# Graph network with relational and mean-aggregation layers over an edge list

A Trainium2 kernel in raw Bass, and a series of changes to it. Each change is traced through the code, then its result is given.

The kernel runs a stack of graph layers over 6250 nodes and 106250 edges, in 13 chunks of 512 nodes. In a relational layer Pool gathers source rows, Vector makes one-hot keys, Tensor sums rows by window and relation and applies the relation weights, and Scalar and Vector evacuate and accumulate. While those layers run, spare slots fill a dense adjacency in DRAM from one-hot products (`hots`, `fill`), which a mean layer later streams back in 196 tiles and multiplies with the node rows. Each engine has its own instruction stream, and hand-written semaphores with cumulative counts order every buffer, several counts starting from a small offset. The PSUM bank `AGG` is shared by window counting, fills and back-transposes, and the bank `IOTA` doubles as `OWN`.

## The inputs

The reference program's inputs, by name, type and shape:

~~~text
x: float32 [6250, 128]
src: int32 [106250]
dst: int32 [106250]
edge_type_8: int32 [106250]
edge_weight: float32 [106250]
L0_gnn_coef1: float32 [8, 4]
L0_gnn_bases1: float32 [4, 128, 128]
L0_gnn_loopw1: float32 [128, 128]
L0_gnn_bias1: float32 [128]
L0_gnn_coef2: float32 [8, 4]
L0_gnn_bases2: float32 [4, 128, 128]
L0_gnn_loopw2: float32 [128, 128]
L0_gnn_bias2: float32 [128]
L0_gnn_coef3: float32 [8, 4]
L0_gnn_bases3: float32 [4, 128, 128]
L0_gnn_loopw3: float32 [128, 128]
L0_gnn_bias3: float32 [128]
L1_gnn_W: float32 [128, 256]
L1_gnn_b: float32 [128]
L2_gnn_w1: float32 [8, 128, 128]
L2_gnn_sl1: float32 [128, 128]
L2_gnn_b1: float32 [128]
L2_gnn_w2: float32 [8, 128, 128]
L2_gnn_sl2: float32 [128, 128]
L2_gnn_b2: float32 [128]
L3_gnn_W: float32 [128, 256]
L3_gnn_b: float32 [128]
~~~

## The kernel

This version passes the check below. Parts that the changes do not touch are left out, as marked.

~~~python
import concourse.bass as bass
from concourse import mybir
from contextlib import ExitStack
F32 = mybir.dt.float32
BF16 = mybir.dt.bfloat16
I32 = mybir.dt.int32
ALU = mybir.AluOpType
ACT = mybir.ActivationFunctionType
AX = mybir.AxisListType
DVE = mybir.EngineType.DVE
SP = mybir.EngineType.SP
D = 128
N_NODES = 6250
N_EDGES = 106250
N_RELS = 8
N_BASES = 4
WIN = 16
KEYS = WIN * N_RELS
HALF = 8
RING = 2 * HALF
BLOCKS = 8
BLOCK = 104
TILES = BLOCKS * BLOCK
TURNS = TILES // RING
QUAD = 4
QUADS = TURNS // QUAD
CHUNK = 512
SUB = CHUNK // D
CHUNKS = -(-N_NODES // CHUNK)
NP = CHUNKS * CHUNK
LAST = N_NODES - (CHUNKS - 1) * CHUNK
LAG = 4
SHORT_LAG = 2
PARTS = 3
MAX_PASSES = -(-N_NODES // WIN)
FAR = 100000.0
EPS = 1e-5
BLOCKS_OF = NP // D
assert LAST <= D
SPAN = 4
OCTS = D // SPAN
LOWS = -(-N_NODES // OCTS)
COLS = OCTS * LOWS
PER_OCT = 2675
OCT_SHIFT = 19
assert all(n * PER_OCT >> OCT_SHIFT == n // LOWS for n in range(N_NODES))
WINDOWS = NP // SPAN
LANES = WINDOWS // D
STEP = 16
STEPS = TILES * D // STEP
STEP_COLS = STEPS // D
REACH = D // STEP
MAX_SLICES = STEPS // REACH
FILLS = WINDOWS // 2
HALVES = FILLS // 4
LIST_ROUNDS = 12
ROUND_GROUPS = [(t, first, min(first + 4, LANES)) for t in (1, 0, 2) for first in range(0, LANES, 4)]
assert len(ROUND_GROUPS) == LIST_ROUNDS
DST_BLOCKS = -(-N_NODES // D)
PIECE = 448
RANGES = [(0, 4), (4, 8), (8, 12), (12, 14)]
PIECES = RANGES[-1][1]
WIDE = 4 * PIECE
assert PIECES * PIECE == COLS == DST_BLOCKS * D
A_TILES = len(RANGES) * DST_BLOCKS
A_BUFS = 4
assert A_TILES % A_BUFS == 0
RANGE_CHUNKS = [[c for c in range(CHUNKS) if a * PIECE < min((c + 1) * CHUNK, COLS) <= b * PIECE] for a, b in RANGES]
STEP_AT = {(r + 1, 4 + 10 * n): c + 1 for r, chunks in enumerate(RANGE_CHUNKS) for n, c in enumerate(chunks)}
NATURAL = KEYS + LOWS
REL, MEAN = "relational", "mean"
LAYERS = [
# ... lines 73 to 80 left out
REL_BEFORE = [sum(x["kind"] == REL for x in LAYERS[:n]) for n in range(len(LAYERS) + 1)]
MEAN_BEFORE = [sum(x["kind"] == MEAN for x in LAYERS[:n]) for n in range(len(LAYERS) + 1)]
NORM_BEFORE = [sum(x["norm"] for x in LAYERS[:n]) for n in range(len(LAYERS) + 1)]
KEPT_BEFORE = [sum(not x["norm"] for x in LAYERS[:n]) for n in range(len(LAYERS) + 1)]
def stored(l):
    return LAYERS[l]["kind"] == MEAN or not LAYERS[l]["norm"]
# ... lines 87 to 125 left out
def is_chunk(c):
    return type(c) is not int or 0 <= c < CHUNKS
def range_of(c):
    return [c in chunks for chunks in RANGE_CHUNKS].index(True)
def blocks_of(c):
    return -(-LAST // D) if type(c) is int and c == CHUNKS - 1 else SUB
def held(c):
    return bass.ds(c * CHUNK, blocks_of(c) * D)
def cols(c):
    return bass.ds(c * CHUNK, CHUNK)
def build(nc, x, x_cols, src, src_cols, dst, dst_next, step_first, etype, edge_rows, coefs, bases, loops, rel_ws, mean_ws,
          biases, mean_biases, out):
    with ExitStack() as ctx:
        def sb(name, shape, dt=F32):
            return ctx.enter_context(nc.sbuf_tensor(name, shape, dt))
        def bank(name):
            return ctx.enter_context(nc.psum_tensor(name, [128, 512], F32))
        def sem(name):
            return ctx.enter_context(nc.semaphore(name))
        tables = [nc.dram_tensor(f"h_table{n}", (NP, D), F32, kind="Internal").ap() for n in range(2)]
        adjacency = [nc.dram_tensor(name, (NP * COLS,), F32, kind="Internal").ap()
# ... lines 147 to 156 left out
        a_in = [bulk[:, n * WIDE:(n + 1) * WIDE] for n in range(A_BUFS)]
        a_sum = bulk[:, A_BUFS * WIDE:(A_BUFS + 1) * WIDE]
        landed_f = scratch.rearrange("p (g t e) -> p g t e", t=3, e=D)
        landed_i = scratch.bitcast(I32).rearrange("p (g t e) -> p g t e", t=3, e=D)
        low_hots = [scratch[:, f * 2 * LOWS:(f + 1) * 2 * LOWS].rearrange("p (w n) -> p w n", w=2) for f in range(4)]
        row_hots = [scratch[:, 8 * LOWS + f * 2 * D:8 * LOWS + (f + 1) * 2 * D].rearrange("p (w n) -> p w n", w=2) for f in range(4)]
        staged = [scratch[:, 8 * LOWS + 8 * D + s * 4 * LOWS:8 * LOWS + 8 * D + (s + 1) * 4 * LOWS] for s in range(2)]
        dst_i, type_i, next_i = (scratch[0:BLOCK, n * BLOCKS * D:(n + 1) * BLOCKS * D].bitcast(I32)
                                 .rearrange("p (c e) -> p c e", e=D) for n in range(3))
        lane_hot = scratch[:, 0:STEP_COLS * D // 2].bitcast(BF16).rearrange("p (c n) -> p c n", n=D)
        group_hot = scratch[:, STEP_COLS * D // 2:STEP_COLS * (D + 14) // 2].bitcast(BF16).rearrange("p (c n) -> p c n", n=14)
        srcT_i = sb("srcT_i", [D, TILES + RING], I32)
        low = sb("low", [BLOCK, BLOCKS])
# ... lines 170 to 233 left out
        SUM = [bank("sum0"), bank("sum1")]
        MSG = [bank("msg0"), bank("msg1")]
        LIN = [bank("lin0"), bank("lin1")]
        IOTA = bank("iota_ps")
        AGG = bank("agg")
        DENSE = [SUM[0], SUM[1], MSG[0], MSG[1]]
        OWN = IOTA
# ... lines 241 to 258 left out
        lanes_set = sem("lanes_set")
        pass_opened = sem("pass_opened")
        steps_in = sem("steps_in")
        steps_marked, steps_counted, counts_set, counts_summed, need_set, need_turned = (
            sem("steps_marked"), sem("steps_counted"), sem("counts_set"), sem("counts_summed"), sem("need_set"), sem("need_turned"))
        slices_set, at_set = sem("slices_set"), sem("at_set")
        at_step = sem("at_step")
        lists_in, list_step, keys_ready, list_turned, list_kept = (
            sem("lists_in"), sem("list_step"), sem("keys_ready"), sem("list_turned"), sem("list_kept"))
        hots_made, filled, fill_kept = sem("hots_made"), sem("filled"), sem("fill_kept")
        a_out = [sem(f"a_out{s}") for s in range(2)]
        a_landed = [sem(f"a_landed{n}") for n in range(A_BUFS)]
        a_multiplied, a_counted, range_kept = sem("a_multiplied"), sem("a_counted"), sem("range_kept")
# ... lines 272 to 287 left out
        X_LOADS = ((0, 3), (3, 6), (6, 9), (9, CHUNKS))
        def dma_before(l, j):
            return sum(stored(n) for n in range(l)) * len(range(j, CHUNKS, 2))
        OPENED = 16
        GATHER_PASS = 16 * TURNS
        def count(P, p, layers_before, i):
            return P * (layers_before * TURNS) + p * TURNS + i
        rows_from = [x] + [tables[(l - 1) % 2] for l in range(1, len(LAYERS))]
        def gathers(s):
            return GATHER_PASS - 16 * QUADS if s == RING - 1 else GATHER_PASS
        def apart(eng):
            eng.sem_inc(waits_passed, 1)
        def store(eng, l, c, j):
            eng.wait_ge(rows_ready, c + (l * CHUNKS + 5))
            if 1 < l < len(LAYERS) - 1 and type(c) is int and c == CHUNKS - 1:
                eng.dma_start(tables[l % 2][c * CHUNK:c * CHUNK + D, :], rows[:, j, 0, :]).then_inc(rows_dma[j], 16)
            elif l < len(LAYERS) - 1:
                eng.dma_start(tables[l % 2][cols(c), :].rearrange("(k p) d -> p k d", p=D),
                              rows[:, j, :, :]).then_inc(rows_dma[j], 16)
            elif type(c) is int and c == CHUNKS - 1:
                eng.dma_start(out[c * CHUNK:N_NODES, :], rows[0:LAST, j, 0, :]).then_inc(rows_dma[j], 16)
            else:
                eng.dma_start(out[cols(c), :].rearrange("(k p) d -> p k d", p=D),
                              rows[:, j, :, :]).then_inc(rows_dma[j], 16)
        def slices_of(eng):
            eng.wait_ge(slices_set, 1)
            return eng.value_load(slices[0:1, 1:2], min_val=0, max_val=MAX_SLICES - 1)
        @block.sync
        def _(sp):
# ... lines 317 to 325 left out
            P = sp.value_load(passes[0:1, 0:1], min_val=1, max_val=MAX_PASSES)
            def lend(l, n, p):
                K = P * (REL_BEFORE[l] * QUADS) + p * QUADS + n
# ... lines 329 to 354 left out
            def load_adjacency(matrix, B, pass_of):
# ... lines 356 to 359 left out
                T = sp.snap(pass_of * A_TILES)
# ... lines 361 to 379 left out
                def restored():
                    if m == 0:
                        sp.wait_ge(list_turned, (more_slices + 2) * LIST_ROUNDS)
                        apart(sp)
# ... lines 384 to 390 left out
        def _(pool):
# ... lines 392 to 394 left out
            nc.gpsimd.iota(iota[:, 0:KEYS].rearrange("p (r v) -> p r v", v=WIN), [[1, N_RELS], [N_RELS, WIN]],
                           base=0, channel_multiplier=0, allow_small_or_imprecise_dtypes=True).then_inc(consts_set, 1)
            nc.gpsimd.iota(iota[:, KEYS:NATURAL], [[1, LOWS]], base=0, channel_multiplier=0,
                           allow_small_or_imprecise_dtypes=True).then_inc(consts_set, 1)
            nc.gpsimd.iota(iota[:, NATURAL:NATURAL + D], [[1, D]], base=0, channel_multiplier=0,
                           allow_small_or_imprecise_dtypes=True).then_inc(consts_set, 1)
            pool.wait_ge(consts_set, 6)
            nc.gpsimd.affine_select(out=ident[:, :], in_=ident[:, :], compare_op=ALU.not_equal, fill=1.0, base=0,
                                    pattern=[[-1, 128]], channel_multiplier=1).then_inc(consts_set, 1)
            nc.gpsimd.iota(tile_i[:, :], [[BLOCK, BLOCKS]], base=0, channel_multiplier=1).then_inc(consts_set, 1)
            nc.gpsimd.iota(chunk_end[:, :], [[CHUNK, CHUNKS]], base=CHUNK, channel_multiplier=0,
                           allow_small_or_imprecise_dtypes=True).then_inc(consts_set, 1)
            nc.gpsimd.memset(round_end[:, 0:1], 0).then_inc(consts_set, 1)
            nc.gpsimd.iota(lane[:, :], [[0, 1]], base=0, channel_multiplier=1,
                           allow_small_or_imprecise_dtypes=True).then_inc(lanes_set, 1)
            nc.gpsimd.iota(window_key[:, :], [[D * D, LANES]], base=0, channel_multiplier=D,
                           allow_small_or_imprecise_dtypes=True).then_inc(lanes_set, 1)
            pool.wait_ge(src_in, 16)
            pool.wait_ge(passes_set, 1)
            P = pool.value_load(passes[0:1, 0:1], min_val=1, max_val=MAX_PASSES)
            more = pool.value_load(passes[0:1, 1:2], min_val=0, max_val=MAX_PASSES - 1)
            def gather_lists():
                for g in range(LANES):
                    nc.gpsimd.indirect_dma_start(
                        out=landed_f[:, g, :, :].rearrange("p t e -> p (t e)"), out_offset=None, in_=edge_rows,
                        in_offset=bass.IndirectOffsetOnAxis(ap=at_i[:, g:g + 1], axis=0)).then_inc(lists_in, 16)
# ... lines 421 to 430 left out
                pool.wait_ge(a_counted, pool.snap(passed * A_TILES + 4))
                apart(pool)
                gather_lists()
                pool.wait_ge(keys_ready, pool.snap(n + 1))
                apart(pool)
                pool.inc_swdge_sem([lists_in], [16 * LANES], mode="sub")
            for l, layer in enumerate(LAYERS):
                r = REL_BEFORE[l]
                if layer["kind"] == MEAN:
                    m = layer["mean"]
                    if m == 0:
                        more_slices = slices_of(pool)
                    first = pool.snap((more_slices + 1) * m)
                    def restored():
                        if m == 0:
                            gather_again(more_slices + 1, more_slices + 1, more_slices)
# ... lines 447 to 476 left out
        def _(act):
# ... lines 478 to 502 left out
            def keep_x(stage, c, bank):
                act.wait_ge(back_turned, c + (stage * CHUNKS + 5))
                act.activation(xT[:, held(c)], bank[:, 0:blocks_of(c) * D], ACT.Copy).then_inc(x_kept, 1)
            def start_acc(layer, c, j):
                act.wait_ge(acc_lin, c + (REL_BEFORE[LAYERS.index(layer)] * CHUNKS + 1))
                at = cols(c) if layer is LAYERS[0] else held(c)
                act.activation(acc[:, at], LIN[j % 2][:, 0:at.size], ACT.Identity,
                               bias=bias[:, layer["lin"]:layer["lin"] + 1]).then_inc(acc_set, 1)
# ... lines 511 to 529 left out
            def build_again(B):
                with act.Fori(0, HALVES) as at:
                    H = act.snap(B * HALVES + at)
                    for f in range(4):
                        keep_fill(adjacency[2], H, at, f)
            act.wait_ge(passes_set, 1)
            act.wait_ge(round_ends_set, 1)
            P = act.value_load(passes[0:1, 0:1], min_val=1, max_val=MAX_PASSES)
            more = act.value_load(passes[0:1, 1:2], min_val=0, max_val=MAX_PASSES - 1)
            more_slices = None
            for l, layer in enumerate(LAYERS):
                rel = layer["kind"] == REL
                r = REL_BEFORE[l]
                if rel:
# ... lines 544 to 556 left out
                    def evacuate(i, k):
                        for h in range(2):
                            evacuate_half(h, k)
                    def evacuate_filling(i, k):
                        m, part_of = layer["fills"]
                        for h in range(2):
                            at = act.snap(i * 2 + (part_of * 2 * TURNS + h))
                            H = act.snap(at + (more_slices + 1) * HALVES) if m else at
# ... lines 565 to 572 left out
                    def again(p):
                        keep_lists(act.snap(first + p + 1))
                        build_again(act.snap(first + p + 1))
                    def restored():
                        if m == 0:
                            keep_lists(act.snap(more_slices + 1))
                    extra_slices(act, more_slices, again, restored)
                def buffer_free(c, j, n):
                    act.wait_ge(rows_dma[j], n * 16 + (16 * dma_before(l, j) + 16))
                if not layer["norm"]:
                    def rows_out(c, j, n, end):
                        if is_chunk(c - 1):
                            act.wait_ge(y_ready, c + r * CHUNKS)
                            apart(act)
                            act.activation(hT[:, held(c - 1)], y[:, 1 - j, 0:blocks_of(c - 1) * D], ACT.Copy).then_inc(y_kept, 1)
                            act.wait_ge(turned, c + (l * CHUNKS + 2))
                            buffer_free(c - 1, 1 - j, n if j else n - 1)
                            held_by = blocks_of(c - 1)
                            act.activation(rows[:, 1 - j, 0:held_by, :].rearrange("p k d -> p (k d)"), LIN[1 - j][:, 0:held_by * D],
                                           ACT.Copy).then_inc(rows_ready, 1)
                        if is_chunk(c - 2):
                            store(act, l, c - 2, j)
# ... lines 595 to 600 left out
                def deviate(c, j):
                    act.wait_ge(var_ready, c + (n_norm * CHUNKS + 1))
                    act.activation(std[:, j, :], mv[:, j, :, 1], ACT.Sqrt, bias=eps[:, 0:1]).then_inc(std_ready, 1)
                def normalise(c, j):
                    act.wait_ge(rstd_done, c + (n_norm * CHUNKS + 1))
                    act.wait_ge(rows_dma[j], c // 2 * 16 + (16 * dma_before(l, j) + 16))
                    act.wait_ge(back_turned, n_norm * CHUNKS + 4 if last_layer else c + (n_norm * CHUNKS + 3))
                    for s in range(blocks_of(c)):
                        ins = act.activation(rows[:, j, s, :], y[:, j, s * D:(s + 1) * D], ACT.Identity,
                                             bias=shift[:, j, s:s + 1], scale=rstd[:, j, s:s + 1])
                    ins.then_inc(rows_ready, 1)
                def keep_own(c, j):
                    act.wait_ge(turned, c + (l * CHUNKS + 3))
                    act.wait_ge(rows_ready, c + (l * CHUNKS + 3))
                    act.activation(y[:, j, 0:blocks_of(c) * D], OWN[:, 0:blocks_of(c) * D], ACT.Copy).then_inc(own_kept, 1)
                def norm_step(c, j, n, end):
                    if not rel and is_chunk(c - 1):
                        keep_own(c - 1, 1 - j)
                    if is_chunk(c - 2):
                        deviate(c - 2, j)
                    if is_chunk(c - 3):
                        if not rel:
                            store(act, l, c - 3, 1 - j)
                        else:
                            act.wait_ge(rows_ready, c + (l * CHUNKS + 2))
                            held_by = blocks_of(c - 3)
                            act.activation(hT[:, held(c - 3)], rows[:, 1 - j, 0:held_by, :].rearrange("p k d -> p (k d)"),
                                           ACT.Copy).then_inc(x_rows_kept, 1)
                        if not last_layer:
                            keep_x(n_norm, c - 3, AGG)
                    if not rel and is_chunk(c - 2):
                        normalise(c - 2, j)
                if rel:
                    edge_passes(act, P, more, r, evacuate)
# ... lines 635 to 639 left out
        def _(pe):
# ... lines 641 to 656 left out
            nc.tensor.matmul(LIN[0][0:1, 0:BLOCK], span[:, :], ident[0:BLOCK, 0:BLOCK],
                             start=True, stop=True).then_inc(turned_in, 1)
            pe.wait_ge(key_set, 1)
            for b in range(2):
                for c in range(4):
                    last = nc.tensor.transpose(SUM[b][:, c * BLOCK:(c + 1) * BLOCK], type_f[:, 4 * b + c, :],
                                               ident[0:BLOCK, 0:BLOCK])
                last.then_inc(turned_in, 1)
            pe.wait_ge(passes_set, 1)
            pe.wait_ge(weights_in, 16 * 4)
            nc.tensor.matmul(AGG[:, 0:3 * N_RELS * N_BASES], ones[0:1, :], coef_row[:, :],
                             start=True, stop=True).then_inc(turned_in, 1)
            def back(layer, c, j, end):
                n = NORM_BEFORE[LAYERS.index(layer)]
                pe.wait_ge(rows_ready, c + (LAYERS.index(layer) * CHUNKS + 5))
                pe.wait_ge(x_kept, c + (n * CHUNKS + 2))
                if layer["kind"] == REL:
# ... lines 674 to 676 left out
                    apart(pe)
                for s in range(blocks_of(c)):
                    last = nc.tensor.transpose(AGG[:, s * D:(s + 1) * D], rows[:, j, s, :], ident[:, :])
                last.then_inc(back_turned, 1)
                if layer["kind"] == REL:
                    pe.wait_ge(x_kept, c + (n * CHUNKS + 3))
                    apart(pe)
            def own(layer, c, j):
                r = REL_BEFORE[LAYERS.index(layer)]
                pe.wait_ge(acc_set, c + (r * CHUNKS + 1))
                at = cols(c) if layer is LAYERS[0] else held(c)
                nc.tensor.matmul(LIN[j % 2][:, 0:at.size], loop_w[:, layer["lin"], :],
                                 nodes[layer["src"]][:, at], start=True, stop=True).then_inc(acc_lin, 1)
            def turn_lists(n):
                pe.wait_ge(keys_ready, n + 1)
                apart(pe)
                for turn_of, (t, first, end) in enumerate(ROUND_GROUPS):
                    if turn_of >= 4:
                        pe.wait_ge(list_kept, n * LIST_ROUNDS + (turn_of - 3))
                        apart(pe)
                    for g in range(first, end):
                        last = nc.tensor.transpose(DENSE[turn_of % 4][:, (g - first) * D:(g - first + 1) * D],
                                                   landed_f[:, g, t, :], ident[:, :])
                    last.then_inc(list_turned, 1)
            def fill(H, f):
                pe.wait_ge(hots_made, H * 4 + (f + 1))
                apart(pe)
                pe.wait_ge(fill_kept, H * 4 + (f + 1))
                apart(pe)
                for w in range(2):
                    last = nc.tensor.matmul(AGG[:, w * LOWS:(w + 1) * LOWS], row_hots[f][:, w, :], low_hots[f][:, w, :],
                                            start=True, stop=True)
                last.then_inc(filled, 1)
            def build_again(B):
                with pe.Fori(0, HALVES) as at:
                    H = pe.snap(B * HALVES + at)
                    for f in range(4):
                        fill(H, f)
            def multiply(pass_of, m, between=None):
                T = pe.snap(pass_of * A_TILES)
                banks = pe.snap(pass_of * PIECES)
                for r, (a, b) in enumerate(RANGES):
                    for n in range(DST_BLOCKS):
                        t = r * DST_BLOCKS + n
                        if n == 0:
                            if r:
                                turn_degrees(pass_of, m, r - 1, between)
                        pe.wait_ge(a_landed[t % A_BUFS], pe.snap(pass_of * (16 * A_TILES // A_BUFS) + (16 * (t // A_BUFS) + 16)))
                        apart(pe)
                        for s in range(b - a):
                            if n == 0:
                                pe.wait_ge(range_kept, banks + (RANGES[r - 1][0] + s + 2 if r else 1))
                                apart(pe)
                            last = nc.tensor.matmul(DENSE[s][:, 0:PIECE], x_rows[:, n, :], a_in[t % A_BUFS][:, s * PIECE:(s + 1) * PIECE],
                                                    start=(n == 0), stop=(n == DST_BLOCKS - 1))
                        last.then_inc(a_multiplied, 1)
                        if between and (r, n) in STEP_AT:
                            between(STEP_AT[r, n])
                turn_degrees(pass_of, m, len(RANGES) - 1, between)
# ... lines 736 to 753 left out
            P = pe.value_load(passes[0:1, 0:1], min_val=1, max_val=MAX_PASSES)
            more = pe.value_load(passes[0:1, 1:2], min_val=0, max_val=MAX_PASSES - 1)
            more_slices = None
            for l, layer in enumerate(LAYERS):
                rel = layer["kind"] == REL
                r = REL_BEFORE[l]
                if rel:
# ... lines 761 to 766 left out
                    else:
                        pe.wait_ge(rows_ready, 4 + CHUNKS * l)
                        if layer["src"] == "x":
                            pe.wait_ge(x_kept, 2 + CHUNKS * NORM_BEFORE[l])
# ... lines 771 to 776 left out
                    if layer["lin"] < 3:
                        W = mix_w
                        pe.wait_ge(part, layer["lin"] + 1)
                    else:
                        W = rel_w[:, layer["lin"] - 3, :, :]
                    def opened(p):
                        pe.wait_ge(pass_opened, P * r + p + 1)
                        apart(pe)
                    def messages_filling(i, k):
                        m, part_of = layer["fills"]
                        at = pe.snap(i * 2 + part_of * 2 * TURNS)
                        first = pe.snap(at + (more_slices + 1) * HALVES) if m else at
                        def between(h, f):
                            fill(first + h, f)
                        messages(i, k, between)
                    def messages(i, k, between=None):
                        gathers_there = pe.snap((i * 3 + 2) // QUAD * 16 + (gathers(RING - 1) * r + 16))
                        lent_there = pe.snap((k + 1) // QUAD * 16 + 1)
                        for h in range(2):
                            for q in (2 * h, 2 * h + 1):
                                pe.wait_ge(onehot_ready[q], k + 1)
                                pe.wait_ge(evacuated[(q + 2) % 4], k + 1)
                                for t in range(4):
                                    if 4 * q + t < RING - 1:
                                        pe.wait_ge(gathered[4 * q + t], i * 16 + (GATHER_PASS * r + 16))
                                    else:
                                        pe.wait_ge(gathered[4 * q + t], gathers_there)
                                        pe.wait_ge(lent_placed, lent_there)
                                    last = nc.tensor.matmul(SUM[q % 2][:, t * KEYS:(t + 1) * KEYS], rows_in[:, 4 * q + t, :],
                                                            onehot[:, 4 * q + t, :], start=True, stop=True)
                                last.then_inc(summed[q], 1)
                                if between:
                                    between(h, q % 2)
                            for q in (2 * h, 2 * h + 1):
                                pe.wait_ge(evacuated[q], k + 1 + h)
                            pe.wait_ge(added, k * RING + HALF * h + HALF)
                            for n in range(N_RELS):
                                if between and n == N_RELS // 2:
                                    between(h, 2)
                                last = nc.tensor.matmul(MSG[h][:, 0:HALF * WIN], W[:, n, :],
                                                        sums[:, h, n, :, :].rearrange("p t v -> p (t v)"),
                                                        start=(n == 0), stop=(n == N_RELS - 1))
                            last.then_inc(messaged[h], 1)
                            if between:
                                between(h, 3)
                else:
                    pe.wait_ge(x_kept, 2 + CHUNKS * NORM_BEFORE[l])
                    pe.wait_ge(rows_ready, 4 + CHUNKS * l)
                    pe.wait_ge(x_rows_kept, 2 + CHUNKS * (layer["mean"] + 1))
                    pe.wait_ge(folded, 3)
                    m = layer["mean"]
                    if m == 0:
                        more_slices = slices_of(pe)
                    first = pe.snap((more_slices + 1) * m)
                def mix_sums(c, j):
# ... lines 832 to 836 left out
                    for s in range(blocks_of(c)):
# ... lines 838 to 841 left out
                        last = nc.tensor.matmul(LIN[j][:, s * D:(s + 1) * D], acc[:, at:at + D], mean_wT[:, m, 1, :],
                                                start=True, stop=True)
                    last.then_inc(turned, 1)
                def turn(c, j):
                    pe.wait_ge(y_ready, c + (r * CHUNKS + 1))
                    pe.wait_ge(rows_ready, c + (l * CHUNKS + 3))
                    for s in range(blocks_of(c)):
                        last = nc.tensor.transpose(LIN[j][:, s * D:(s + 1) * D], y[:, j, s * D:(s + 1) * D], ident[:, :])
                    last.then_inc(turned, 1)
                def mark_steps():
                    pe.wait_ge(steps_marked, 1)
                    for c in range(STEP_COLS):
                        nc.tensor.matmul(AGG[:, 0:LANES], lane_hot[:, c, :], group_hot[:, c, 0:LANES],
                                         start=(c == 0), stop=(c == STEP_COLS - 1))
                    nc.tensor.matmul(AGG[:, 32:33], ones[0:BLOCK, :], unsorted[:, :], start=True, stop=True).then_inc(steps_counted, 1)
                    pe.wait_ge(counts_set, 1)
                    nc.tensor.matmul(AGG[:, 64:64 + LANES], above[:, :], counts[:, :], start=True, stop=True)
                    nc.tensor.matmul(AGG[:, 96:96 + LANES], ones[:, :], counts[:, :], start=True, stop=True).then_inc(counts_summed, 1)
                    pe.wait_ge(need_set, 1)
                    nc.tensor.matmul(AGG[0:1, 128:256], need[:, :], ident[:, :], start=True, stop=True).then_inc(need_turned, 1)
                def rel_step(c, j, n, end):
                    if is_chunk(c - 1):
# ... lines 864 to 868 left out
                def mean_step(c):
                    if is_chunk(c - 1):
                        mix_sums(c - 1, (c - 1) % 2)
                    if l < len(LAYERS) - 1 and is_chunk(c - 3):
                        back(layer, c - 3, (c - 3) % 2, None)
                if rel:
                    edge_passes(pe, P, more, r, messages, opened)
                    opened(more)
                    edge_chunks(nc, pe, P, more, r, messages_filling if layer["fills"] else messages, round_end, rel_step,
                                CHUNKS + 3 if layer["norm"] else CHUNKS + 1, LAG if layer["norm"] else SHORT_LAG)
                else:
                    def again(p):
                        turn_lists(pe.snap(first + p + 1))
                        build_again(pe.snap(first + p + 1))
                        multiply(pe.snap(first + p), m)
                    def restored():
                        if m == 0:
                            turn_lists(pe.snap(more_slices + 1))
                    extra_slices(pe, more_slices, again, restored)
                    multiply(pe.snap(first + more_slices), m, mean_step)
# ... lines 889 to 891 left out
        def _(dve):
            steps_done = [0]
            def link(ins):
                steps_done[0] += 1
                ins.then_inc(dve_step, 1)
                dve.wait_ge(dve_step, steps_done[0])
# ... lines 898 to 910 left out
            link(nc.vector.tensor_reduce(span[:, :], high[:, :], AX.X, ALU.max))
            nc.vector.tensor_scalar(low[:, :], low[:, :], float(NP - WIN), None, ALU.min).then_inc(low_set, 1)
            dve.wait_ge(low_set, 1)
            for c in range(BLOCKS):
# ... lines 915 to 947 left out
            P = dve.value_load(passes[0:1, 0:1], min_val=1, max_val=MAX_PASSES)
            more = dve.value_load(passes[0:1, 1:2], min_val=0, max_val=MAX_PASSES - 1)
            more_slices = None
            for l, layer in enumerate(LAYERS):
# ... lines 952 to 1018 left out
                    nc.vector.tensor_tensor(lane_hot, IOTA[:, NATURAL:NATURAL + D].unsqueeze(1).broadcast_to(each),
                                            step_f[:, 0, :].unsqueeze(2).broadcast_to(each), ALU.is_equal)
                    nc.vector.tensor_scalar(above[:, :], iota[:, NATURAL:NATURAL + D], lane[:, 0:1], None, ALU.is_gt)\
                      .then_inc(steps_marked, 1)
                def place_windows():
                    dve.wait_ge(steps_counted, 1)
                    link(nc.vector.tensor_copy(counts[:, :], AGG[:, 0:LANES]))
                    link(nc.vector.tensor_scalar(in_order[:, 0:1], AGG[:, 32:33], 0.5, None, ALU.is_lt))
                    nc.vector.tensor_scalar(in_order[:, 1:2], AGG[:, 32:33], 0.5, float(STEPS), ALU.is_ge, ALU.mult).then_inc(counts_set, 1)
                    dve.wait_ge(counts_summed, 1)
                    link(nc.vector.tensor_copy(begin[:, :], AGG[:, 96:96 + LANES]))
                    link(nc.vector.tensor_tensor_scan(through[:, :], begin[:, :], IOTA[:, KEYS:KEYS + 1].broadcast_to([D, LANES]),
                                                      IOTA[:, KEYS:KEYS + 1], ALU.add, ALU.max))
                    link(nc.vector.tensor_tensor(through[:, :], through[:, :], begin[:, :], ALU.subtract))
                    link(nc.vector.tensor_tensor(begin[:, :], through[:, :], AGG[:, 64:64 + LANES], ALU.add))
                    link(nc.vector.tensor_tensor(end_at[:, :], begin[:, :], counts[:, :], ALU.add))
                    link(nc.vector.tensor_scalar(begin[:, :], begin[:, :], -1.0, 0.0, ALU.add, ALU.max))
                    link(nc.vector.tensor_scalar(begin[:, :], begin[:, :], in_order[:, 0:1], None, ALU.mult))
                    link(nc.vector.tensor_tensor(end_at[:, :], end_at[:, :], begin[:, :], ALU.subtract))
                    link(nc.vector.tensor_reduce(need[:, :], end_at[:, :], AX.X, ALU.max))
                    nc.vector.tensor_scalar(need[:, :], need[:, :], in_order[:, 1:2], 1.0, ALU.max, ALU.max).then_inc(need_set, 1)
                    link(nc.vector.tensor_copy(at_f[:, :], begin[:, :]))
                    dve.wait_ge(need_turned, 1)
                    link(nc.vector.tensor_reduce(need_row[:, :], AGG[0:1, 128:256], AX.X, ALU.max))
                    for n, added_to in enumerate((REACH - 1, -1)):
                        ins = nc.vector.tensor_scalar(need_i[:, n:n + 1], need_row[:, :], float(added_to), None, ALU.add)
                    link(ins)
                    nc.vector.tensor_scalar(slices[:, :], need_i[:, :], REACH.bit_length() - 1, None,
                                            ALU.logical_shift_right).then_inc(slices_set, 1)
                    nc.vector.tensor_copy(at_i[:, :], at_f[:, :]).then_inc(at_set, 1)
                def key_lists(n):
                    done = dve.snap(n * 4) if type(n) is not int else n * 4
                    dve.wait_ge(lists_in, 16 * LANES if type(n) is int else 2 * 16 * LANES)
                    dve.wait_ge(lanes_set, 2)
                    source, target = landed_i[:, :, 0, :], landed_i[:, :, 1, :]
                    octant = row_key[:, :].bitcast(I32).rearrange("p (g e) -> p g e", e=D)
                    nc.vector.tensor_scalar(octant, source, float(PER_OCT), None, ALU.mult).then_inc(list_step, 1)
                    dve.wait_ge(list_step, done + 1)
                    nc.vector.tensor_scalar(octant, octant, OCT_SHIFT, None, ALU.logical_shift_right).then_inc(list_step, 1)
                    dve.wait_ge(list_step, done + 2)
                    nc.vector.scalar_tensor_tensor(landed_f[:, :, 0, :], octant, -float(LOWS), source, ALU.mult, ALU.add).then_inc(list_step, 1)
                    nc.vector.scalar_tensor_tensor(landed_f[:, :, 1, :], target, float(OCTS), octant, ALU.mult, ALU.add).then_inc(list_step, 1)
                    dve.wait_ge(list_step, done + 4)
                    nc.vector.tensor_tensor(landed_f[:, :, 1, :], landed_f[:, :, 1, :],
                                            window_key[:, :].unsqueeze(2).broadcast_to([D, LANES, D]), ALU.subtract).then_inc(keys_ready, 1)
                def hots(H, at, weighted):
                    for f in range(4):
                        dve.wait_ge(filled, H * 4 + (f + 1))
                        apart(dve)
                        w = at * 8 + 2 * f
                        each = [D, 2, LOWS]
                        nc.vector.tensor_tensor(low_hots[f], IOTA[:, KEYS:NATURAL].unsqueeze(1).broadcast_to(each),
                                                low_key[:, bass.ds(w, 2)].unsqueeze(2).broadcast_to(each), ALU.is_equal)
                        if weighted:
                            for n in range(2):
                                ins = nc.vector.tensor_scalar(row_hots[f][:, n, :], IOTA[:, NATURAL:NATURAL + D],
                                                              row_key[:, bass.ds(w + n, 1)], weight_of[:, bass.ds(w + n, 1)],
                                                              ALU.is_equal, ALU.mult)
                        else:
                            each = [D, 2, D]
                            ins = nc.vector.tensor_tensor(row_hots[f], IOTA[:, NATURAL:NATURAL + D].unsqueeze(1).broadcast_to(each),
                                                          row_key[:, bass.ds(w, 2)].unsqueeze(2).broadcast_to(each), ALU.is_equal)
                        ins.then_inc(hots_made, 1)
                def build_again(B, weighted):
                    with dve.Fori(0, HALVES) as at:
                        hots(dve.snap(B * HALVES + at), at, weighted)
                def count_in(pass_of, between=None):
                    T = dve.snap(pass_of * A_TILES)
# ... lines 1087 to 1123 left out
                    def fill_at(i, h):
                        of, part_of = layer["fills"]
                        at = dve.snap(i * 2 + (part_of * 2 * TURNS + h))
                        hots(dve.snap(at + (more_slices + 1) * HALVES) if of else at, at, of == 0)
                    def opened(p):
                        onehots(0, 0, dve.snap(count(P, p, r, 0)))
                        dve.wait_ge(acc_set, 2 + CHUNKS * (r + 1))
# ... lines 1131 to 1141 left out
                    def turn_filling(i, k):
                        turn(i, k, True)
# ... lines 1144 to 1154 left out
                    nc.vector.memset(acc[:, :], 0.0).then_inc(mean_cleared, 1)
                    nc.vector.memset(degrees[:, :], 0.0).then_inc(mean_cleared, 1)
                    dve.wait_ge(mean_cleared, 2 * m + 2)
                n_norm = NORM_BEFORE[l]
                def combine(c, j):
                    dve.wait_ge(turned, c + (l * CHUNKS + 3))
                    dve.wait_ge(own_kept, m * CHUNKS + c + 1)
                    for s in range(blocks_of(c)):
                        b = c * SUB + s
                        ins = nc.vector.scalar_tensor_tensor(y[:, j, s * D:(s + 1) * D], LIN[j][:, s * D:(s + 1) * D],
                                                             share[:, b:b + 1], y[:, j, s * D:(s + 1) * D], ALU.mult, ALU.add)
                    ins.then_inc(combined, 1)
                    dve.wait_ge(combined, m * CHUNKS + c + 1)
                    for s in range(blocks_of(c)):
                        ins = nc.vector.bn_stats(stats[:, j, s, :], y[:, j, s * D:(s + 1) * D])
                    ins.then_inc(stats_done, 1)
                def columns(c, j, end):
                    dve.wait_ge(added, P * (r * TILES) + more * TILES + end * RING + RING)
                    dve.wait_ge(turned, c + (l * CHUNKS + 1))
                    if not layer["norm"] and not (type(c) is int and c < 2):
                        dve.wait_ge(y_kept, c + (KEPT_BEFORE[l] * CHUNKS - 1))
# ... lines 1176 to 1186 left out
                def moments(c, j):
                    dve.wait_ge(turned, c + (l * CHUNKS + 3))
                    for s in range(blocks_of(c)):
                        ins = nc.vector.bn_stats(stats[:, j, s, :], LIN[j][:, s * D:(s + 1) * D])
                    ins.then_inc(stats_done, 1)
# ... lines 1192 to 1241 left out
                    def again(p):
                        done = dve.snap(first + p)
                        nc.vector.tensor_scalar(at_f[:, :], at_f[:, :], float(REACH), float(STEPS), ALU.add, ALU.min).then_inc(at_step, 1)
                        dve.wait_ge(at_step, dve.snap(done + 1))
                        apart(dve)
                        nc.vector.tensor_copy(at_i[:, :], at_f[:, :]).then_inc(at_set, 1)
                        key_lists(dve.snap(done + 1))
                        dve.wait_ge(list_kept, dve.snap(done * LIST_ROUNDS + 2 * LIST_ROUNDS))
                        apart(dve)
                        build_again(dve.snap(done + 1), m == 0)
                        count_in(done)
                    def restored():
                        if m == 0:
                            nc.vector.tensor_copy(at_f[:, :], begin[:, :]).then_inc(at_step, 1)
                            dve.wait_ge(at_step, more_slices + 1)
                            apart(dve)
                            nc.vector.tensor_copy(at_i[:, :], at_f[:, :]).then_inc(at_set, 1)
                            key_lists(dve.snap(more_slices + 1))
                            dve.wait_ge(list_kept, more_slices * LIST_ROUNDS + 2 * LIST_ROUNDS)
                            apart(dve)
# ... lines 1262 to 1265 left out
def kernel(x, src, dst, edge_type_8, edge_weight,
# ... lines 1267 to 1276 left out
    def padded(edges, value):
        return _np.concatenate([edges, _np.full(TILES * D - N_EDGES, value, edges.dtype)])
    def by_tile(edges):
        return edges.reshape(-1, D).T
# ... lines 1281 to 1308 left out
    operands = [nc.dram_tensor(name, array.shape, _mybir.dt.from_np(array.dtype), kind="ExternalInput").ap()
                for name, array in arrays.items()]
    out = nc.dram_tensor("out_0_dram", (N_NODES, D), _mybir.dt.float32, kind="ExternalOutput").ap()
# ... lines 1312 to 1315 left out
~~~

## The check

Each version is built for the chip and then run in the instruction-level simulator with its race detector on. The run must end, and the outputs must be finite and agree with the reference within bounds. A version can fail by a data race (a PSUM bank conflict among them), a semaphore race, a deadlock, NaN or inf, wrong values, a read of memory that it has not written, or a refusal by the build. The simulator fills memory that was never written with NaN and refuses most reads of bytes that still belong to an earlier tile.

## Change 1, to the kernel above

~~~diff
--- before.py
+++ after.py
@@ -160,6 +160,8 @@
         landed_i = scratch.bitcast(I32).rearrange("p (g t e) -> p g t e", t=3, e=D)
         low_hots = [scratch[:, f * 2 * LOWS:(f + 1) * 2 * LOWS].rearrange("p (w n) -> p w n", w=2) for f in range(4)]
         row_hots = [scratch[:, 8 * LOWS + f * 2 * D:8 * LOWS + (f + 1) * 2 * D].rearrange("p (w n) -> p w n", w=2) for f in range(4)]
+        low_marks, row_marks = ([hot.rearrange("p w n -> p (w n)").bitcast(BF16)[:, 0:2 * n].rearrange("p (w n) -> p w n", w=2) for hot in hots]
+                                for hots, n in ((low_hots, LOWS), (row_hots, D)))
         staged = [scratch[:, 8 * LOWS + 8 * D + s * 4 * LOWS:8 * LOWS + 8 * D + (s + 1) * 4 * LOWS] for s in range(2)]
         dst_i, type_i, next_i = (scratch[0:BLOCK, n * BLOCKS * D:(n + 1) * BLOCKS * D].bitcast(I32)
                                  .rearrange("p (c e) -> p c e", e=D) for n in range(3))
@@ -262,7 +264,7 @@
         steps_marked, steps_counted, counts_set, counts_summed, need_set, need_turned = (
             sem("steps_marked"), sem("steps_counted"), sem("counts_set"), sem("counts_summed"), sem("need_set"), sem("need_turned"))
         slices_set, at_set = sem("slices_set"), sem("at_set")
-        at_step = sem("at_step")
+        at_step, lists_lowered = sem("at_step"), sem("lists_lowered")
         lists_in, list_step, keys_ready, list_turned, list_kept = (
             sem("lists_in"), sem("list_step"), sem("keys_ready"), sem("list_turned"), sem("list_kept"))
         hots_made, filled, fill_kept = sem("hots_made"), sem("filled"), sem("fill_kept")
@@ -409,6 +411,7 @@
                            allow_small_or_imprecise_dtypes=True).then_inc(lanes_set, 1)
             nc.gpsimd.iota(window_key[:, :], [[D * D, LANES]], base=0, channel_multiplier=D,
                            allow_small_or_imprecise_dtypes=True).then_inc(lanes_set, 1)
+            pool.sem_inc(lists_lowered, 1)
             pool.wait_ge(src_in, 16)
             pool.wait_ge(passes_set, 1)
             P = pool.value_load(passes[0:1, 0:1], min_val=1, max_val=MAX_PASSES)
@@ -434,6 +437,7 @@
                 pool.wait_ge(keys_ready, pool.snap(n + 1))
                 apart(pool)
                 pool.inc_swdge_sem([lists_in], [16 * LANES], mode="sub")
+                pool.sem_inc(lists_lowered, 1)
             for l, layer in enumerate(LAYERS):
                 r = REL_BEFORE[l]
                 if layer["kind"] == MEAN:
@@ -698,20 +702,20 @@
                         last = nc.tensor.transpose(DENSE[turn_of % 4][:, (g - first) * D:(g - first + 1) * D],
                                                    landed_f[:, g, t, :], ident[:, :])
                     last.then_inc(list_turned, 1)
-            def fill(H, f):
+            def fill(H, f, weighted):
                 pe.wait_ge(hots_made, H * 4 + (f + 1))
                 apart(pe)
                 pe.wait_ge(fill_kept, H * 4 + (f + 1))
                 apart(pe)
                 for w in range(2):
-                    last = nc.tensor.matmul(AGG[:, w * LOWS:(w + 1) * LOWS], row_hots[f][:, w, :], low_hots[f][:, w, :],
-                                            start=True, stop=True)
+                    row, of = (row_hots[f], low_hots[f]) if weighted else (row_marks[f], low_marks[f])
+                    last = nc.tensor.matmul(AGG[:, w * LOWS:(w + 1) * LOWS], row[:, w, :], of[:, w, :], start=True, stop=True)
                 last.then_inc(filled, 1)
-            def build_again(B):
+            def build_again(B, weighted):
                 with pe.Fori(0, HALVES) as at:
                     H = pe.snap(B * HALVES + at)
                     for f in range(4):
-                        fill(H, f)
+                        fill(H, f, weighted)
             def multiply(pass_of, m, between=None):
                 T = pe.snap(pass_of * A_TILES)
                 banks = pe.snap(pass_of * PIECES)
@@ -787,7 +791,7 @@
                         at = pe.snap(i * 2 + part_of * 2 * TURNS)
                         first = pe.snap(at + (more_slices + 1) * HALVES) if m else at
                         def between(h, f):
-                            fill(first + h, f)
+                            fill(first + h, f, m == 0)
                         messages(i, k, between)
                     def messages(i, k, between=None):
                         gathers_there = pe.snap((i * 3 + 2) // QUAD * 16 + (gathers(RING - 1) * r + 16))
@@ -879,7 +883,7 @@
                 else:
                     def again(p):
                         turn_lists(pe.snap(first + p + 1))
-                        build_again(pe.snap(first + p + 1))
+                        build_again(pe.snap(first + p + 1), m == 0)
                         multiply(pe.snap(first + p), m)
                     def restored():
                         if m == 0:
@@ -1048,6 +1052,9 @@
                     nc.vector.tensor_copy(at_i[:, :], at_f[:, :]).then_inc(at_set, 1)
                 def key_lists(n):
                     done = dve.snap(n * 4) if type(n) is not int else n * 4
+                    if type(n) is not int:
+                        dve.wait_ge(lists_lowered, n)
+                        apart(dve)
                     dve.wait_ge(lists_in, 16 * LANES if type(n) is int else 2 * 16 * LANES)
                     dve.wait_ge(lanes_set, 2)
                     source, target = landed_i[:, :, 0, :], landed_i[:, :, 1, :]
~~~

The change adds bf16 views `low_marks` and `row_marks`, has `fill` read them when not `weighted`, and adds a semaphore `lists_lowered` between Pool and `key_lists`. Two things are to be checked: whether `lists_lowered` reaches `n` before each register-valued `key_lists(n)` needs it, and whether `hots` writes the operands of an unweighted fill in the dtype and layout that `fill` reads.

`lists_lowered` is raised once after the `window_key` iota, so it is 1 before any gather. Each `key_lists(n)` ends by raising `keys_ready` once. The tail of `gather_again` waits for `keys_ready` at `n + 1`, subtracts `16 * LANES` and adds 1. The rise that `key_lists(n)` needs therefore follows `key_lists(n - 1)`, and n = 1 is met by the first increment. This place holds.

`LOWS` is 196. For an unweighted fill `hots` still writes `low_hots[f]` and `row_hots[f]` in float32, 392 and 256 elements, a match being 0x3F800000. `fill` now reads `low_marks[f]`, 392 bf16 elements: the first 784 of those 1568 bytes, which hold window 0 alone.

Each float32 appears as two bf16 values, a 0 and then the match. Half 0 of `low_marks[f]` covers lows 0 to 97 of window 0, low k at column 2k + 1; half 1 covers lows 98 to 195 of the same window. `row_marks[f]` is displaced likewise, and window 1 is never read. `hots_made` orders all of it, so nothing races, but the unweighted adjacency comes out finite and wrong.

Verdict: it gives wrong values.

Result: the version gave wrong values.

~~~text
output 0 (6250, 128): relative error 3.864e-01 (under 2e-2 is asked for); farthest at (2308, 71): -1.1284408569335938 for 0.5090473890304565
~~~

## Change 2, to the kernel above

~~~diff
--- before.py
+++ after.py
@@ -1022,9 +1022,9 @@
                       .then_inc(steps_marked, 1)
                 def place_windows():
                     dve.wait_ge(steps_counted, 1)
-                    link(nc.vector.tensor_copy(counts[:, :], AGG[:, 0:LANES]))
+                    nc.vector.tensor_copy(counts[:, :], AGG[:, 0:LANES]).then_inc(counts_set, 1)
                     link(nc.vector.tensor_scalar(in_order[:, 0:1], AGG[:, 32:33], 0.5, None, ALU.is_lt))
-                    nc.vector.tensor_scalar(in_order[:, 1:2], AGG[:, 32:33], 0.5, float(STEPS), ALU.is_ge, ALU.mult).then_inc(counts_set, 1)
+                    link(nc.vector.tensor_scalar(in_order[:, 1:2], AGG[:, 32:33], 0.5, float(STEPS), ALU.is_ge, ALU.mult))
                     dve.wait_ge(counts_summed, 1)
                     link(nc.vector.tensor_copy(begin[:, :], AGG[:, 96:96 + LANES]))
                     link(nc.vector.tensor_tensor_scan(through[:, :], begin[:, :], IOTA[:, KEYS:KEYS + 1].broadcast_to([D, LANES]),
~~~

The change moves the `counts_set` increment in `place_windows` from the second `in_order` instruction to the copy into `counts`, and links that `in_order` instruction through `dve_step`. Two things are to be checked: whether the Vector reads of `AGG[:, 32:33]` are ordered against the matmuls into `AGG` that follow `counts_set`, and whether `counts` is complete when those matmuls read it.

`AGG` is one [128, 512] float32 bank, 2048 bytes on every partition. `place_windows` reads it three times in a row: columns `0:LANES` into `counts`, then column 32 in each `in_order` instruction. In `mark_steps` Tensor passes `pe.wait_ge(counts_set, 1)` and writes `AGG[:, 64:64 + LANES]`.

The increment now sits on the first of the three reads. Once that copy completes, Tensor may start its matmul while Vector runs the `ALU.is_lt` read of `AGG[:, 32:33]`. `link` raises `dve_step` and makes Vector wait for itself; it holds nothing on Tensor. The columns are disjoint, but the Trainium skill's PSUM page says that two engines on the same bank and quadrant collide whichever bytes they touch, and here both use all 128 partitions. The `ALU.is_ge` read is exposed too, but it comes second.

At the other place, the increment fires when the copy completes, so `counts` is whole for the `above` matmul. The first `in_order` read and that matmul stay unordered on one bank, a data race that a chip would report as a collision if the two overlap in time.

Verdict: it fails with a data race.

Result: the version failed with a data race.

~~~text
PsumBankConflict: PSUM bank conflict (core 0): PE WRITE(agg) and the earlier DVE READ(agg) both use PSUM bank 7, partitions 0-31, and nothing orders them: the earlier instruction is DVE instruction #258 and engine PE is only synchronized with DVE instructions through #257. Two engines may not access one 2048-byte PSUM bank within the same 32-partition quadrant at the same time, reads included and whether or not their bytes overlap (here partitions 0-127 on DVE and 0-127 on PE): the bank is one single-ported RAM per partition and the hardware does not arbitrate. On trn2 the NEFF runs to completion and NRT reports TRAINIUM_NC_ERROR_TYPE_PSUM_COLLISION (NRT_EXEC_COMPLETED_WITH_ERR, code 1004), a colliding read can return corrupted data and a colliding Activation or DVE write is mostly dropped; measured for every pairing of a PE write, an Activation read or write and a DVE read or write in one block, clean across quadrants and across banks. Order the two with a semaphore wait, or put them on different banks. (neuron-cc's scheduler fences such pairs, in a pass concourse does not run; Tile serializes the accesses to each PSUM bank.)
[cut]
~~~

## Change 3, to the kernel above

~~~diff
--- before.py
+++ after.py
@@ -680,7 +680,6 @@
                 last.then_inc(back_turned, 1)
                 if layer["kind"] == REL:
                     pe.wait_ge(x_kept, c + (n * CHUNKS + 3))
-                    apart(pe)
             def own(layer, c, j):
                 r = REL_BEFORE[LAYERS.index(layer)]
                 pe.wait_ge(acc_set, c + (r * CHUNKS + 1))
@@ -822,7 +821,6 @@
                 else:
                     pe.wait_ge(x_kept, 2 + CHUNKS * NORM_BEFORE[l])
                     pe.wait_ge(rows_ready, 4 + CHUNKS * l)
-                    pe.wait_ge(x_rows_kept, 2 + CHUNKS * (layer["mean"] + 1))
                     pe.wait_ge(folded, 3)
                     m = layer["mean"]
                     if m == 0:
~~~

The change removes, on the Tensor engine, the `apart(pe)` after the last `x_kept` wait in `back` and the `x_rows_kept` wait before a mean layer. Two things are to be checked: whether the consecutive waits stay correct without the `waits_passed` increment, and whether the remaining waits order every mean-layer matmul after the Scalar engine's writes of `hT`.

`apart` is `eng.sem_inc(waits_passed, 1)`, executed on the same stream after the wait it follows. In `back` the line `pe.wait_ge(x_kept, c + (n * CHUNKS + 3))` stays and holds every later Tensor instruction until Scalar's copy of chunk c out of `AGG` is complete. All engines add to `waits_passed`, so its value names no event. Waits standing in a row must each pass, as `onehot_ready` and `evacuated` do in `messages`.

In a relational layer with norm, `norm_step` puts two Scalar instructions per chunk in this order: the copy into `hT`, then `keep_x(n_norm, c - 3, AGG)`, which raises `x_kept`. The Trainium skill's PSUM page gives Scalar a strict FIFO queue. `back` expects `x_kept` to start at 2 and rise once per chunk, so the remaining wait for `2 + CHUNKS * NORM_BEFORE[l]` covers all 13 chunks of every earlier norm layer, in a relational one each behind its `hT` copy.

In layers without norm, `rows_out` writes `hT` before the Scalar copy that raises `rows_ready`, and `4 + CHUNKS * l` covers those. The removed wait repeated an order that these two counts already give.

Verdict: it passes the check.

Result: the version passed the check.

## Change 4, to the kernel above

~~~diff
--- before.py
+++ after.py
@@ -1158,7 +1158,7 @@
                 n_norm = NORM_BEFORE[l]
                 def combine(c, j):
                     dve.wait_ge(turned, c + (l * CHUNKS + 3))
-                    dve.wait_ge(own_kept, m * CHUNKS + c + 1)
+                    dve.wait_ge(rows_ready, c + (l * CHUNKS + 3))
                     for s in range(blocks_of(c)):
                         b = c * SUB + s
                         ins = nc.vector.scalar_tensor_tensor(y[:, j, s * D:(s + 1) * D], LIN[j][:, s * D:(s + 1) * D],
~~~

The change makes `combine` wait on `rows_ready`, at the count `keep_own` uses, in place of `own_kept`. Two things are to be checked: whether the copy from `OWN` into `y` in `keep_own` has completed before `combine` reads and overwrites `y`, and whether `rows_ready` can reach the awaited count without the work of the waiting `combine`.

In a mean layer Scalar's `keep_own(c, j)` waits for `turned` at `c + (l * CHUNKS + 3)` and `rows_ready` at `c + (l * CHUNKS + 3)`, then copies `OWN` into `y[:, j, 0:blocks_of(c) * D]` and raises `own_kept`. Vector's `combine(c, j)` reads that same `y[:, j, ...]` as the addend of its `scalar_tensor_tensor` and writes the sum back over it. It now waits for `turned` and `rows_ready` at exactly the counts that release `keep_own`.

Both engines are therefore let go by the same two events. Scalar may still be writing `y`, or not have begun, when Vector reads it; only the rise of `own_kept`, on the copy itself, marked its completion. Chunk 0 of the first mean layer already has the unordered pair.

The awaited `rows_ready` count is reachable: with the offset of 4 it means that chunk c - 2 has been normalised, which needs the statistics of an earlier `combine`, not of this one. So nothing blocks. Vector runs on into a read of `y` unordered against Scalar's write, a data race that on a chip could add to stale values.

Verdict: it fails with a data race.

Result: the version failed with a data race.

~~~text
RaceCondition: Single-core race (core 0)
READ(y) without proper synchronization with prior op WRITE(y) which is Activation instruction #2052, but this READ is only synchronized with Activation instructions through #2051.
Prior Instruction I-27843 : ACT Activation wait:S[rows_ready]>=42 out=[dt.float32@y_set:[[1024, 128], [1, 512]]] in=[dt.float32@iota_ps_set:[[512, 128], [1, 512]], 0, 1, 0] func=ActivationFunctionType.Copy  update:S[own_kept]++1
[cut]
~~~
